# A change to a kernel

A Trainium2 kernel in raw Bass. Each change is traced through the code before it is run; then its result is given, and at the end why.

## The inputs

From the reference program:

~~~python
kernel_name = 'mk_seq_postln_d2_jaxref_r8_2346e7'
~~~

The reference program's inputs, by name, type and shape:

~~~text
L0_attn_x: float32 [4, 512, 128]
L0_attn_A_log: float32 [1, 1, 64]
L0_attn_Dmat: float32 [64, 128]
L0_attn_W_in: float32 [256, 128]
L0_attn_b_in: float32 [256]
L0_attn_W_xp: float32 [64, 128]
L0_attn_b_xp: float32 [64]
L0_attn_W_out: float32 [128, 128]
L0_attn_b_out: float32 [128]
L0_attn_gamma: float32 [128]
L0_attn_beta: float32 [128]
L0_ffn_gate_w: float32 [64, 128]
L0_ffn_gate_bias: float32 [64]
L0_ffn_Wg: float32 [64, 88, 128]
L0_ffn_Wu: float32 [64, 88, 128]
L0_ffn_Wd: float32 [64, 128, 88]
L0_ffn_Sg: float32 [176, 128]
L0_ffn_Su: float32 [176, 128]
L0_ffn_Sd: float32 [128, 176]
L1_attn_Wq: float32 [128, 128]
L1_attn_bq: float32 [128]
L1_attn_Wk: float32 [128, 128]
L1_attn_bk: float32 [128]
L1_attn_Wv: float32 [128, 128]
L1_attn_bv: float32 [128]
L1_attn_Wo: float32 [128, 128]
L1_attn_bo: float32 [128]
L1_ffn_k0: bool [256, 512]
L1_ffn_k1: bool [512, 512]
L1_ffn_k2: bool [512, 128]
L1_ffn_s0: float32 []
L1_ffn_s1: float32 []
L1_ffn_s2: float32 []
~~~

## The kernel

This version passes the check below. Parts that the changes do not touch are left out, as marked.

~~~python
from contextlib import ExitStack
import concourse.bass as bass
from concourse import mybir
P = 128
ALU = mybir.AluOpType
ACT = mybir.ActivationFunctionType
F32 = mybir.dt.float32
BF16 = mybir.dt.bfloat16
U8 = mybir.dt.uint8
U32 = mybir.dt.uint32
I32 = mybir.dt.int32
AX_X = mybir.AxisListType.X
EPS = 1e-5
ROUTED_SCALE = 2.5
HEADS = 16
# ... lines 16 to 22 stand in the diff
    T = B * L
    NT = T // P
    TB = L // P
    S = dmat.shape[0]
    E = gate_w.shape[1]
    EG = E // GROUPS
    I2 = w_gu.shape[2]
    I = I2 // 2
    KI = 96
    TILES = (NT // 2, NT // 2)
    FIRST = (0, TILES[0])
    BODY = 16
    BLOCKS = [-(-(n * P * TOP_K + E * (P - 1)) // (P * BODY)) * BODY for n in TILES]
    BODIES = [n // BODY for n in BLOCKS]
    NB = sum(BLOCKS)
    MINGLED = NT - BODIES[0] - 2
    NPAIR = NB // 2
# ... lines 40 to 44 left out
    AHEAD_ROWS = (TOP_K, TOP_K)
    HD = M // HEADS
    HG = 4
    GB = HEADS // HG
    NGR = B * GB
    SCALE = float(M) ** -0.5
# ... lines 51 to 60 left out
    MINE = TILES[0] - 2
# ... lines 62 to 74 left out
    PLACE = {chunk: n for n, chunk in enumerate(CHUNKS)}
# ... lines 76 to 90 left out
    with ExitStack() as ctx:
        def sb(name, shape, dt=F32):
            return ctx.enter_context(nc.sbuf_tensor(name, shape, dt))
        def sem(name):
            return ctx.enter_context(nc.semaphore(name))
# ... lines 96 to 106 left out
        rstd = sb("rstd", [P, NT])
        minus_half = sb("minus_half", [P, TB])
        idf = sb("idf", [P, P])
        idb = sb("idb", [P, P], BF16)
        marks = sb("marks", [P, 2], BF16)
        w_in_s = sb("w_in_s", [P, 2 * M])
        w_xp_s = sb("w_xp_s", [P, S])
        dmat_s = sb("dmat_s", [P, M])
        w_out_s = sb("w_out_s", [P, M])
        gamma_s, beta_s = sb("gamma_s", [P, 1]), sb("beta_s", [P, 1])
        b_in_s = sb("b_in_s", [P, 2])
        b_xp_s, decay = sb("b_xp_s", [P, 1]), sb("decay", [P, 1])
        b_qk_s = sb("b_qk_s", [P, 2])
        rows = sb("rows", [P, 3, M])
        bias_row = sb("bias_row", [P, E])
        gate_s = sb("gate_s", [P, E])
        sc = sb("sc", [P, NT, E])
# ... lines 124 to 143 stand in the diff
        tab = sb("tab", [1, AHEAD + NB], I32)
        dst = sb("dst", [P, NT, TOP_K])
        idx = sb("idx", [P, NT, TOP_K], U32)
        wk = sb("wk", [P, NT, TOP_K])
        wsum = sb("wsum", [P, TOP_K])
        picked = g1[:].rearrange("p t g a -> p (t g a)").rearrange("p (k e) -> p k e", e=E)
        sg = sb("sg", [P, 2, 2, I])
        hm = sb("hm", [P, 2, 2, KI])
        hmT = sb("hmT", [P, 2, 2, P])
        xbT = sb("xbT", [P, 2, 2, P])
        wsh_s = sb("wsh_s", [P, 2 * I2])
        wshd_s = sb("wshd_s", [P, 2, M])
        w_qkv_s = sb("w_qkv_s", [P, 3 * M])
        w_o_s = sb("w_o_s", [P, M])
        kb = sb("kb", [P, 2, F], U8)
        kb1 = sb("kb1", [P, FC, F], U8)
        kb2 = sb("kb2", [P, FC, M], U8)
# ... lines 161 to 167 left out
        spare = slice(half, half + 3 * TOP_K * M)
# ... lines 169 to 172 left out
        gb = big[:, 2:4].rearrange("p a (s k m) -> p (a s) k m", k=TOP_K, m=M)
        gb2 = arena[:, spare].rearrange("p (s k m) -> p s k m", k=TOP_K, m=M)
        late_slot = big[:, 1, T - TOP_K * M:T].rearrange("p (k m) -> p k m", m=M)
# ... lines 176 to 184 left out
        assert FC * L == T and 2 * hidden_parts + T <= half and 2 * hidden_parts <= E * M and hidden_parts <= 2 * T
        xp = arena[:, 0:hidden_parts].bitcast(BF16).rearrange("p (c n) -> p c n", c=NP)
        pair = big[:, 2:4].rearrange("p a n -> p (a n)")
        h1, h2 = ([a.bitcast(BF16).rearrange("p (c k n) -> p c k n", c=NP, k=FC) for a in two] for two in
                  ((arena[:, hidden_parts:2 * hidden_parts], arena[:, E * I2:E * I2 + hidden_parts]),
                   (arena[:, E * I2 + hidden_parts:E * I2 + 2 * hidden_parts], pair[:, 0:hidden_parts])))
        hid, rest = (a.rearrange("p (c n) -> p c n", c=FC) for a in (big[:, 0], arena[:, 2 * hidden_parts:2 * hidden_parts + T]))
        qf, qr, oT = (t[:].rearrange("p t e -> p (t e)").rearrange("p (o n) -> p o n", o=2) for t in (sc, ra, ch))
        parts = places[:].rearrange("p a n -> p (a n)").rearrange("p (o c n) -> p o c n", o=2, c=NP)
        vs = keep[:].rearrange("p t e -> p (t e)").rearrange("p (k m h c) -> p k m h c", k=2, m=TB, h=HG)
        mx = sb("mx", [P, 2, HG * TB])
        mr = sb("mr", [P, 2, HG * TB])
        mp = sb("mp", [P, 2, P // (HG * TB), HG * TB], BF16)
        zeros = sb("zeros", [P, 4 * M])
        mT = sb("mT", [NP * HG * TB, 2, P], BF16)
        rc = sb("rc", [P, TB, HG])
        untouched = -(-HG * L // (2 * min(I2, M)))
# ... lines 202 to 210 stand in the diff
                return gb[:, t % 4]
            return late_slot if n % 4 == 3 else gb2[:, n % 4]
        ps = ctx.enter_context(nc.psum_tensor("ps", [P, 8, 512], F32))
        xd, od = ([nc.dram_tensor(f"{n}{f}", (BLOCKS[f] * P, M), F32, kind="Internal").ap() for f in range(2)] for n in ("xd", "od"))
        scr = [nc.dram_tensor(f"scr{o}", (B, PARTS[o], HD, HEADS, L), BF16, kind="Internal").ap() for o in range(2)]
        s_idf = sem("s_idf")
        s_x = [sem(f"s_x{q}") for q in range(B)]
        s_w, s_wx, s_wo, s_we, s_wa = sem("s_w"), sem("s_wx"), sem("s_wo"), sem("s_we"), sem("s_wa")
        s_one, s_below = sem("s_one"), sem("s_below")
        s_idb, s_const, s_decay = sem("s_idb"), sem("s_const"), sem("s_decay")
        s_st, s_rstd, s_v, s_p, s_xn = sem("s_st"), sem("s_rstd"), sem("s_v"), sem("s_p"), sem("s_xn")
        s_tr, s_trs = sem("s_tr"), sem("s_trs")
        s_xz, s_xzs, s_u, s_h = sem("s_xz"), sem("s_xzs"), sem("s_u"), sem("s_h")
# ... lines 224 to 230 stand in the diff
        rows_back, comb, summed, s_wk = sem("rows_back"), sem("comb"), sem("summed"), sem("s_wk")
        xt_ready, x_copied, s_sh = sem("xt_ready"), sem("x_copied"), sem("s_sh")
        gu_ready, sg_ready, hm_ready = sem("gu_ready"), sem("sg_ready"), sem("hm_ready")
        th_ready, th_copied, d_ready, acc_done = sem("th_ready"), sem("th_copied"), sem("d_ready"), sem("acc_done")
        s_qk, s_qks, s_part, s_split = sem("s_qk"), sem("s_qks"), sem("s_part"), sem("s_split")
        s_pw = [sem(f"s_pw{o}") for o in range(2)]
        s_stk = [sem(f"s_stk{r}") for r in range(2 * GB)]
        s_blank, s_vv, s_vvs = sem("s_blank"), sem("s_vv"), sem("s_vvs")
        stack_ready = sem("stack_ready")
        s1_ready, s1_free, split_done = sem("s1_ready"), sem("s1_free"), sem("split_done")
        mT_ready, mT_copied, max_in = sem("mT_ready"), sem("mT_copied"), sem("max_in")
        s2_ready, exp_ready, pv_done = sem("s2_ready"), sem("exp_ready"), sem("pv_done")
        vs_ready, o_evac, o_turn, o_norm = sem("vs_ready"), sem("o_evac"), sem("o_turn"), sem("o_norm")
        rc_done, s_vs = sem("rc_done"), sem("s_vs")
        s_pr, s_kf, s_f, s_fs, s_out, s_r = sem("s_pr"), sem("s_kf"), sem("s_f"), sem("s_fs"), sem("s_out"), sem("s_r")
        s_fo, s_hid, s_rest, s_mid, s_xp = sem("s_fo"), sem("s_hid"), sem("s_rest"), sem("s_mid"), sem("s_xp")
        block = ctx.enter_context(nc.Block())
# ... lines 248 to 269 left out
        def _(sp):
# ... lines 271 to 273 left out
            for dst, src in ((decay[0:S], a_log), (decay[S:2 * S], a_log), (gamma_s[:], gamma), (beta_s[:], beta),
                             (w_in_s[:], w_in), (b_in_s[:], b_in)):
                sp.dma_start(dst, src).then_inc(s_w, 16)
            for dst, src in ((w_xp_s[:], w_xp), (b_xp_s[0:S], b_xp), (b_xp_s[S:2 * S], b_xp), (dmat_s[0:S], dmat),
                             (dmat_s[S:2 * S], dmat)):
                sp.dma_start(dst, src).then_inc(s_wx, 16)
            for dst, src in ((w_out_s[:], w_out), (rows[:, 0], b_out.broadcast_to([P, M])),
                             (gate_s[:], gate_w), (bias_row[:], gate_bias.broadcast_to([P, E]))):
                sp.dma_start(dst, src).then_inc(s_wo, 16)
            def clear_rows(f):
                sp.dma_start(xd[f].rearrange("(p b c) m -> p b (c m)", p=P, c=4),
                             zeros[:].unsqueeze(1).broadcast_to([P, BLOCKS[f] // 4, 4 * M])).then_inc(s_zero[f], 16)
            sp.wait_ge(s_zeros, 1)
# ... lines 287 to 292 left out
            sp.dma_start(arena[I:KI, E * I2:E * (I2 + M)].rearrange("p (a n) -> p a n", n=4 * M),
                         zeros[I:KI].unsqueeze(1).broadcast_to([KI - I, E // 4, 4 * M])).then_inc(s_we, 16)
            clear_rows(1)
            for dst, src in ((rows[:, 1], b_v.broadcast_to([P, M])), (rows[:, 2], b_o.broadcast_to([P, M])),
                             (w_qkv_s[:], w_qkv), (w_o_s[:], w_o), (b_qk_s[:], b_qk), (s_row[:], s012.broadcast_to([P, 3])),
                             (kb[:], k0.rearrange("(a p) n -> p a n", p=P)), (kb1[:], k1.rearrange("(c p) n -> p c n", p=P)),
                             (kb2[:], k2.rearrange("(c p) n -> p c n", p=P))):
                sp.dma_start(dst, src).then_inc(s_wa, 16)
            for f in range(2):
                sp.wait_ge(s_eid, f + 1)
                for c in range(COLS[f]):
                    at, n = AHEAD + f * BLOCKS[0] + P * c, min(P, BLOCKS[f] - P * c)
                    sp.dma_start(tab[0:1, at:at + n], eid[0:n, f * COLS[0] + c:f * COLS[0] + c + 1]).then_inc(s_tab, 16)
            for r in range(AHEAD_ROWS[0]):
                sp.wait_ge(s_sc[0][r], 16 * (TILES[0] * TOP_K // AHEAD_ROWS[0]))
# ... lines 308 to 312 left out
            def quad_out(r, body, dst, at):
                sp.wait_ge(acc_done, body * 8 + (2 * r + 4))
                sp.dma_start(dst[:, bass.ds(at, 1)].rearrange("p a j m -> p (a j) m"), ob[:, r]).then_inc(stq[r], 16)
            def quads(body, src, at, dst, store):
                for r in range(4):
                    quad_in(r, body, src, at + r)
                    if r >= 2:
                        quad_out(r - 2, body, dst, store + (r - 2))
                    else:
                        quad_out(r + 2, body - 1, dst, store + (r - 2))
# ... lines 323 to 331 left out
            for r in range(AHEAD_ROWS[1]):
                sp.wait_ge(s_sc[1][r], 16 * (TILES[1] * TOP_K // AHEAD_ROWS[1]))
# ... lines 334 to 347 left out
            sp.wait_ge(d_ready, NT + (BLOCKS[0] + untouched * TILES[1]) // 2)
# ... lines 349 to 382 left out
        @block.gpsimd
        def _(pool):
            pn = [0]
            def own(ins):
                pn[0] += 1
                ins.then_inc(s_p, 1)
                pool.wait_ge(s_p, pn[0])
            def rstd_of(k):
                pool.wait_ge(s_st, k + 1)
                q = k % B
                r = rstd[:, TB * q:TB * q + TB]
                own(pool.tensor_scalar(r, mv[:, TB * q:TB * q + TB, 1], EPS, None, ALU.add))
                pool.tensor_tensor(r, r, minus_half[:], ALU.pow).then_inc(s_rstd, 1)
            own(pool.memset(minus_half[:], -0.5))
            own(pool.memset(zeros[:], 0.0))
            pool.sem_inc(s_zeros, 1)
# ... lines 399 to 421 stand in the diff
            own(pool.affine_select(out=marks[:], in_=marks[:], pattern=[[0, 2]], compare_op=ALU.is_ge, fill=0.0, base=-KM,
                                   channel_multiplier=1))
            pool.sem_inc(s_below, 1)
            for q in range(B, 2 * B):
# ... lines 426 to 434 stand in the diff
                        if n >= flying:
                            pool.wait_ge(s_sc[f][n % flying], 16 * (n // flying))
                        pool.indirect_dma_start(out=xd[f], out_offset=bass.IndirectOffsetOnAxis(ap=idx[:, t, k:k + 1], axis=0),
                                                in_=xt[:, t], in_offset=None).then_inc(s_sc[f][n % flying], 16)
            own(pool.memset(vs, 0.0))
            own(pool.memset(vs[:, :, :, :, HD:HD + 1], 1.0))
            pool.sem_inc(s_vs, 1)
            def bring(f, t, slot, first=0, last=TOP_K):
                for k in range(first, last):
                    if t >= 1:
                        pool.wait_ge(g_in[k], 16 * t)
                    pool.indirect_dma_start(out=slot[:, k], out_offset=None, in_=od[f],
                                            in_offset=bass.IndirectOffsetOnAxis(ap=idx[:, t, k:k + 1], axis=0)).then_inc(g_in[k], 16)
            def landed(t):
                for k in range(TOP_K):
                    pool.wait_ge(g_in[k], 16 * (t + 1))
            def sum_rows(t):
# ... lines 452 to 454 left out
                own(pool.tensor_tensor(slot, slot, wk[:, t].unsqueeze(2).broadcast_to([P, TOP_K, M]), ALU.mult))
                for n in (4, 2, 1):
                    own(pool.tensor_tensor(slot[:, 0:n], slot[:, 0:n], slot[:, n:2 * n], ALU.add))
                own(pool.tensor_tensor(tmp[:, t], slot[:, 0], xb[:, t], ALU.add))
# ... lines 459 to 462 left out
            for t in range(TILES[0]):
                if t >= 4:
                    pool.wait_ge(comb, TOP_K * (t - 3))
# ... lines 466 to 472 left out
                bring(0, t, gb[:, t % 4], 5, TOP_K)
# ... lines 474 to 478 left out
            bring(1, FIRST[1], back_slot(FIRST[1]))
            rstd_of(2 * B + 1)
            for t in range(FIRST[1] + 1, NT):
# ... lines 482 to 484 left out
                bring(1, t, back_slot(t), 2, TOP_K)
                sum_rows(t - 1)
            sum_rows(NT - 1)
            def qk_parts(b):
                for o in range(2):
                    pool.wait_ge(s_qks, 2 * b + o + 1)
                    own(pool.tensor_tensor(qr[:, o], qf[:, o], parts[:, o, 0], ALU.subtract))
                    own(pool.tensor_copy(parts[:, o, 1], qr[:, o]))
                    pool.tensor_tensor(parts[:, o, 2], qr[:, o], parts[:, o, 1], ALU.subtract).then_inc(s_part, 1)
# ... lines 494 to 498 left out
            own(pool.tensor_scalar(upper, kb[:, 0], 2.0, None, ALU.mult))
            own(pool.tensor_scalar(lower, kb[:, 1], 2.0, None, ALU.mult))
            own(pool.tensor_tensor(w0, upper, lower, ALU.subtract))
            own(pool.tensor_scalar(w1, kb1[:], 2.0, -1.0, ALU.mult, ALU.add))
            own(pool.tensor_scalar(w2, kb2[:], 2.0, -1.0, ALU.mult, ALU.add))
            pool.tensor_scalar(s_row[:, 0:2], s_row[:, 0:2], 2.0, None, ALU.mult).then_inc(s_kf, 1)
            pool.wait_ge(s_xn, 3 * B)
            pool.tensor_tensor(xb[:], xt[:], rows[:, 2:3].broadcast_to([P, NT, M]), ALU.add).then_inc(s_xb, 1)
            for q in range(3 * B, 4 * B - 1):
                rstd_of(q)
            for n, (b, layer, c) in enumerate(CHUNKS[:-1]):
# ... lines 510 to 515 left out
            for a, (lo, hi) in enumerate(ENDS):
# ... lines 517 to 520 left out
        def _(act):
# ... lines 522 to 527 left out
            def turned(k, dst, **how):
                act.wait_ge(s_tr, k + 1)
                act.activation(dst, ps[:, k % B, :], ACT.Identity, **how).then_inc(s_trs, 1)
            for b in range(B):
                turned(b, xT[:, L * b:L * b + L], scale=gamma_s[:], bias=beta_s[:])
            for o, (dst, f) in enumerate(((xpT, ACT.Silu), (zT, ACT.Sigmoid))):
                for b in range(B):
                    act.wait_ge(s_xz, B * o + b + 1)
                    act.activation(dst[:, b], ps[:, 4 + b, :], f, bias=b_in_s[:, o:o + 1]).then_inc(s_xzs, 1)
            for a in range(2):
# ... lines 538 to 540 left out
                act.activation(sc[:, NT // 2 * a:NT // 2 * (a + 1), :], ps[:, 4 + a, :].rearrange("p (t e) -> p t e", e=E),
# ... lines 542 to 549 left out
            def act_pair(s, u, earlier=0, beside=None):
# ... lines 551 to 558 left out
                if beside is not None:
                    beside(s)
# ... lines 561 to 585 left out
            def blank(i, o):
                top, at = ((P, 0), (KI, E * I2))[o]
                cols = HG * L // 2
                ins = act.activation(arena[64:top, at + cols * i:at + cols * i + cols], marks[64:top].bitcast(F32).broadcast_to([top - 64, cols]), ACT.Copy)
# ... lines 590 to 593 left out
            act.wait_ge(d_ready, NT + (BLOCKS[0] + untouched * TILES[1]) // 2)
            def beside(s):
                what, b = WITH_PAIRS.get(s, ("", 0))
                if what == "x":
                    turn_in(b, beside_pairs(s))
                elif what:
                    qk_in(b, "qk".index(what), beside_pairs(s))
            for s in range(EARLY, NPAIR + DN):
                act_pair(s, s % 8, 0, beside)
# ... lines 603 to 635 left out
            def hidden(n, cols=slice(0, L)):
                b, layer, c = CHUNKS[n]
                act.wait_ge(s_f, n + 1)
                act.activation((h1, h2)[layer][b % 2][:, 0, c, cols], ps[:, n % FC, cols], ACT.Relu, scale=s_row[:, layer:layer + 1])
                if n >= FC:
                    act.wait_ge(s_rest, n - FC + 1)
                act.activation(hid[:, n % FC, cols], ps[:, n % FC, cols], ACT.Relu, scale=s_row[:, layer:layer + 1]).then_inc(s_hid, 1)
            def act_group(i, k):
                for mt in range(1, TB):
                    if isinstance(i, int) and i == 0 and mt == 1:
                        act.wait_ge(summed, TILES[0] - MINE)
# ... lines 647 to 667 left out
            act.wait_ge(comb, TOP_K * MINE)
# ... lines 669 to 685 left out
            for lo, hi in ENDS:
                hidden(len(CHUNKS) - 1, slice(lo, hi))
        @block.vector
        def _(v):
            vn = [0]
            def own(ins):
                vn[0] += 1
                ins.then_inc(s_v, 1)
                v.wait_ge(s_v, vn[0])
# ... lines 695 to 701 left out
            def normalise(dst, src, k):
# ... lines 703 to 705 left out
                for t in range(TB * q, TB * q + TB):
                    ins = v.tensor_scalar(dst[:, t], src[:, t], mv[:, t, 0:1], rstd[:, t:t + 1], ALU.subtract, ALU.mult)
                ins.then_inc(s_xn, 1)
            v.memset(dst[0:1], 1.0).then_inc(s_one, 1)
            own(v.memset(cnt[:, 0:2], 0.0))
# ... lines 711 to 722 left out
            for j in range(B // 2):
                v.wait_ge(s_u, 2 * j + 2)
                own(v.tensor_scalar(uT[:, j], ps[:, j, :], b_xp_s[:], None, ALU.add))
                v.tensor_tensor_scan(hT[:, j], decay[:].broadcast_to([P, L]), uT[:, j], 0.0, ALU.mult, ALU.add).then_inc(s_h, 1)
            for b in range(B):
                v.wait_ge(s_y, b + 1)
                v.wait_ge(s_xzs, B + b + 1)
                v.tensor_tensor(ysT[:, :, b], ps[:, 4 + b, :], zT[:, b], ALU.mult).then_inc(s_ys, 1)
            def add_mixer(q):
                v.wait_ge(s_yo, q + 1)
                own(v.scalar_tensor_tensor(out=tmp[:, TB * q:TB * q + TB], in0=xt[:, TB * q:TB * q + TB], scalar=2.0,
                                           in1=ps[:, q].rearrange("p (t m) -> p t m", m=M), op0=ALU.mult, op1=ALU.add))
# ... lines 735 to 737 left out
            normalise(xt, tmp, B)
            normalise(xt, tmp, B + 1)
            add_mixer(2)
            add_mixer(3)
            v.wait_ge(s_const, 1)
            def shared(t):
                if t < NT:
                    v.wait_ge(sg_ready, t + 1)
                    v.tensor_tensor(hm[:, t % 2, :, 0:I], sg[:, t % 2], ps[:, 2 + t % 2, I2:2 * I2].rearrange("p (a i) -> p a i", a=2),
                                    ALU.mult).then_inc(hm_ready, 1)
                if t >= 2:
                    v.wait_ge(d_ready, t - 1)
                    v.tensor_tensor(xb[:, t - 2], ps[:, 6 + t % 2, 0:M], xt[:, t - 2], ALU.add).then_inc(s_sh, 1)
            def route(f):
                def beside(*steps):
                    if f == 1:
                        for t in steps:
# ... lines 755 to 761 stand in the diff
                c4 = fch.rearrange("p t (g a) -> p t g a", a=EG)
                m1, m2, m3, m4 = g1[:, ts], g2[:, ts], g3[:, ts], g4[:, ts]
                v.tensor_tensor(m1, c4[:, :, :, 0:4], c4[:, :, :, 4:8], ALU.max)
                own(v.tensor_tensor(m2, c4[:, :, :, 0:4], c4[:, :, :, 4:8], ALU.min))
                beside(0)
                r4, q4 = (a[:, :, 0:2 * GROUPS].rearrange("p t (g a) -> p t g a", a=2) for a in (fra, frb))
                v.tensor_tensor(m3, m1[:, :, :, 0:2], m1[:, :, :, 2:4], ALU.max)
                v.tensor_tensor(r4, m1[:, :, :, 0:2], m1[:, :, :, 2:4], ALU.min)
                own(v.tensor_tensor(q4, m2[:, :, :, 0:2], m2[:, :, :, 2:4], ALU.max))
                own(v.tensor_tensor(m4, r4, q4, ALU.max))
                beside(1)
                first, second, third = fra[:, :, 32:40], fra[:, :, 40:48], fra[:, :, 48:56]
                v.tensor_tensor(first, m3[:, :, :, 0], m3[:, :, :, 1], ALU.max)
                v.tensor_tensor(second, m3[:, :, :, 0], m3[:, :, :, 1], ALU.min)
                own(v.tensor_tensor(third, m4[:, :, :, 0], m4[:, :, :, 1], ALU.max))
# ... lines 777 to 856 stand in the diff
            own(v.tensor_scalar(cnt[:], cnt[:], ROUTED_SCALE, None, ALU.mult))
            own(v.tensor_tensor(rb[:], ra[:], cnt[:].unsqueeze(2).broadcast_to([P, NT, E]), ALU.mult))
            def weights_of(t, step):
                ts = bass.ds(t, 1)
                if step == 0:
                    v.tensor_tensor(picked, ch[:, ts].broadcast_to([P, TOP_K, E]),
                                    dst[:, ts].rearrange("p t k -> p (t k)").unsqueeze(2).broadcast_to([P, TOP_K, E]), ALU.is_equal).then_inc(s_wk, 1)
                    return
                v.wait_ge(s_wk, t * 4 + step)
                if step == 1:
                    v.tensor_tensor(picked, picked, rb[:, ts].broadcast_to([P, TOP_K, E]), ALU.mult).then_inc(s_wk, 1)
                elif step == 2:
                    v.tensor_reduce(wsum[:], picked, AX_X, ALU.add).then_inc(s_wk, 1)
                else:
                    v.tensor_copy(wk[:, ts].rearrange("p t k -> p (t k)"), wsum[:]).then_inc(s_wk, 1)
            def dve_pair(s, u):
                static = isinstance(s, int)
                if not static or GU <= s < NPAIR + GU:
                    v.wait_ge(sg_ready, s + (NT - GU + 1))
                    v.tensor_tensor(hm[:, (u - GU) % 2, :, 0:I], sg[:, (u - GU) % 2],
                                    ps[:, 2 + (u - GU) % 2, 0:2 * I2].rearrange("p (a i) -> p a i", a=2)[:, :, I:I2], ALU.mult).then_inc(hm_ready, 1)
# ... lines 878 to 880 left out
            def dve_body(t, s0, back=None):
                for u in range(8):
                    dve_pair(s0 + u, u)
                    if back is not None:
                        add_row(back, u)
                    if u % 2:
                        weights_of(t, u // 2)
            def add_row(t, k):
                if k >= 1:
                    v.wait_ge(comb, t * TOP_K + k)
                ts = bass.ds(t, 1)
                v.scalar_tensor_tensor(out=tmp[:, ts], in0=gb[:, bass.ds(t % 4, 1), k], scalar=wk[:, ts, k], in1=(tmp if k else xb)[:, ts],
                                       op0=ALU.mult, op1=ALU.add).then_inc(comb, 1)
# ... lines 894 to 898 left out
            def qk_part(b, o, step):
                if step == 0:
                    v.wait_ge(s_qks, 2 * b + o + 1)
                    v.tensor_tensor(qr[:, o], qf[:, o], parts[:, o, 0], ALU.subtract).then_inc(s_split, 1)
# ... lines 903 to 906 left out
                else:
                    v.tensor_tensor(parts[:, o, 2], qr[:, o], parts[:, o, 1], ALU.subtract).then_inc(s_part, 1)
# ... lines 909 to 912 left out
            for s in range(EARLY, NPAIR):
# ... lines 914 to 920 left out
                if s == EARLY:
                    v.wait_ge(comb, TOP_K * TB)
# ... lines 923 to 930 left out
            def v_in(b, bank):
                v.wait_ge(s_vv, b + 1)
                v.tensor_tensor(vt[:, GB * b:GB * b + GB].rearrange("p g m c -> p m g c"),
                                ps[:, bank].rearrange("p (m g c) -> p m g c", m=TB, g=GB),
                                rows[:, 1:2].rearrange("p a (g c) -> p a g c", g=GB).broadcast_to([P, TB, GB, HG * HD]),
                                ALU.add).then_inc(s_vvs, 1)
            def row_max(i, k, h, a):
                v.wait_ge(s1_ready, 2 * HG * i + (2 * h + a + 1))
                v.tensor_reduce(mx[:, k, TB * h + 2 * a:TB * h + 2 * a + 2], ps[:, 2 * a:2 * a + 2, :], AX_X,
# ... lines 940 to 945 left out
            def norm_out(i, k, step):
# ... lines 947 to 952 left out
                dst = otg[:, bass.ds(i // GB, 1), :, bass.ds(i % GB, 1), :].rearrange("p b m g (h c) -> p (b m) (g h) c", h=HG)
                v.tensor_tensor(dst, turnedv[:, :, :, 0:HD], rc[:].unsqueeze(3).broadcast_to([P, TB, HG, HD]),
                                ALU.mult).then_inc(o_norm, 1)
            def split_max(i, k, step):
                nm, r = mx[:, k], mr[:, k]
                if step == 0:
# ... lines 959 to 961 left out
                    v.scalar_tensor_tensor(out=mp[:, k, 0], in0=nm, scalar=-1.0, in1=zeros[:, 0:HG * TB], op0=ALU.mult, op1=ALU.add).then_inc(s_r, 1)
                elif step == 1:
                    v.wait_ge(s_r, 3 * i + 1)
                    v.scalar_tensor_tensor(out=r, in0=nm, scalar=-1.0, in1=mp[:, k, 0], op0=ALU.mult, op1=ALU.subtract).then_inc(s_r, 1)
# ... lines 966 to 968 left out
                else:
                    v.wait_ge(s_r, 3 * i + 3)
                    v.tensor_tensor(mp[:, k, 2], r, mp[:, k, 1], ALU.subtract).then_inc(split_done, 1)
            def dve_group(i, k):
                ahead = not isinstance(i, int) or i + 2 < NGR
                after = not isinstance(i, int) or i + 1 < NGR
                for h in range(HG):
                    for a in range(2):
# ... lines 977 to 980 left out
                        if isinstance(i, int):
# ... lines 982 to 985 left out
                            for b, i0 in ((1, 0), (2, 4)):
                                for n, place in enumerate(PARTS_AT):
# ... lines 988 to 1006 left out
            for h in range(HG):
                for a in range(2):
                    row_max(1, 1, h, a)
                    if h == 1 and a == 0:
                        v.wait_ge(summed, TILES[0] - MINE)
# ... lines 1012 to 1021 left out
            def add_x(q):
                v.wait_ge(s_pr, q + 1)
                own(v.tensor_tensor(tmp[:, TB * q:TB * q + TB], ps[:, q if q < B - 1 else 7].rearrange("p (t m) -> p t m", m=M),
                                    xb[:, TB * q:TB * q + TB], ALU.add))
                stats(tmp, q)
            def mlp_input(q):
                v.wait_ge(s_trs, INPUTS[q])
                cols = slice(L * q, L * q + L)
                own(v.tensor_tensor(qr[:, q % 2], xT[:, cols], xp[:, 0, cols], ALU.subtract))
                own(v.tensor_copy(xp[:, 1, cols], qr[:, q % 2]))
                v.tensor_tensor(xp[:, 2, cols], qr[:, q % 2], xp[:, 1, cols], ALU.subtract).then_inc(s_xp, 1)
            def last_part(n, a=0, cols=slice(0, L)):
# ... lines 1034 to 1036 left out
                v.tensor_tensor(h[:, 2, c, cols], rest[:, n % FC, cols], h[:, 1, c, cols], ALU.subtract).then_inc(s_fs, 1)
            def first_rest(n, a=0, cols=slice(0, L)):
# ... lines 1039 to 1042 left out
                v.tensor_tensor(rest[:, n % FC, cols], hid[:, n % FC, cols], (h1, h2)[layer][b % 2][:, 0, c, cols],
                                ALU.subtract).then_inc(s_rest, 1)
# ... lines 1045 to 1048 left out
            def add_mlp(q):
# ... lines 1050 to 1055 left out
                for a, src in enumerate(made):
                    cols = slice(TB * q + n * a, TB * q + n * a + n)
                    ins = v.scalar_tensor_tensor(out=tmp[:, cols], in0=src, scalar=s_row[:, 2:3], in1=xt[:, cols], op0=ALU.mult, op1=ALU.add)
# ... lines 1059 to 1102 left out
            first_rest(n, 0, slice(*ENDS[0]))
            first_rest(n, 1, slice(*ENDS[1]))
            last_part(n, 0, slice(*ENDS[0]))
            last_part(n, 1, slice(*ENDS[1]))
# ... lines 1107 to 1109 left out
        def _(pe):
# ... lines 1111 to 1139 left out
            for q in range(B):
                pe.matmul(ps[:, q, :], dst[0:1].rearrange("p t k -> p (t k)"), rows[0:1, 0:1].broadcast_to([1, TB, M]), start=True, stop=False)
# ... lines 1142 to 1148 left out
            def shared_expert():
                pe.wait_ge(s_we, 16 * 6)
                pe.wait_ge(s_lgs, 2)
                pe.wait_ge(s_idx, 1)
# ... lines 1153 to 1161 left out
                        pe.wait_ge(th_copied, t - 1)
                        if t >= 4:
                            pe.wait_ge(s_sh, t - 3)
                        for a in range(2):
                            ins = pe.matmul(ps[:, 6 + t % 2, 0:M], hmT[0:KI, t % 2, a], wshd_s[0:KI, a], start=(a == 0), stop=(a == 1))
                        ins.then_inc(d_ready, 1)
                pe.wait_ge(s_sh, NT)
            for f in range(2):
                for b in range(2 * f, 2 * f + 2):
                    pe.wait_ge(s_xn, B + b + 1)
                    turn(B + b, lambda t: xt[:, t])
                for t in range(HT):
                    if t % TB == 0:
                        pe.wait_ge(s_trs, B + 2 * f + t // TB + 1)
                    ins = pe.matmul(ps[:, 4 + f, E * t:E * t + E], xT[:, P * (HT * f + t):P * (HT * f + t) + P], gate_s[:],
                                    start=True, stop=True)
                ins.then_inc(s_lg, 1)
# ... lines 1179 to 1191 stand in the diff
                    pe.wait_ge(th_copied, s + (NT - DN + 1))
                    pe.wait_ge(acc_done, s - (DN - 1))
                    if copied is not None:
                        copied(s - 1)
                    for a in range(2):
                        ins = pe.matmul(ps[:, 6 + (u - DN) % 2, M * a:M * a + M], hmT[0:KI, (u - DN) % 2, a],
                                        wd_s[0:KI, bass.ds(expert(2 * (u - DN) + a), 1), :].rearrange("p a n -> p (a n)"), start=True, stop=True)
                    ins.then_inc(d_ready, 1)
                if beside is not None:
                    beside(s)
                if not static or TH <= s < NPAIR + TH:
                    pe.wait_ge(hm_ready, s + (NT - TH + 1))
                    for a in range(2):
                        ins = pe.transpose(ps[0:KI, 4 + (u - TH) % 2, P * a:P * a + P], hm[:, (u - TH) % 2, a], idf[:])
                    ins.then_inc(th_ready, 1)
                if not static or GU <= s < NPAIR + GU:
                    pe.wait_ge(x_copied, s - (GU - 1))
# ... lines 1209 to 1221 left out
            def pe_pairs(first, s0, pairs, beside=None, copied=None, last=None):
# ... lines 1223 to 1230 left out
                for u in range(pairs):
                    later = pairs == 8 and u in (1, 3, 5)
                    pe_pair(s0 + u, u, lambda b: ids[b], (lambda: load_ids(u // 2)) if later else None, beside, copied)
                    if last is not None:
                        last(s0 + u)
            pe.wait_ge(s_tab, 16 * sum(COLS))
            pe.wait_ge(s_idx, 2)
# ... lines 1238 to 1242 left out
            def turn_in(b, dst):
                pe.wait_ge(s_xn, 2 * B + b + 1)
                for t in range(TB):
                    ins = pe.transpose(dst[:, P * t:P * t + P], xt[:, TB * b + t], idf[:])
                ins.then_inc(s_tr, 1)
            def q_or_k(b, o, dst):
                pe.wait_ge(s_trs, 2 * B + b + 1)
                pe.wait_ge(s_qks, 2 * b + o)
                pe.matmul(dst, w_qkv_s[:, M * o:M * o + M], xT[:, L * b:L * b + L], start=True, stop=True).then_inc(s_qk, 1)
            def beside(s):
                what, b = WITH_PAIRS.get(s, ("", 0))
                if what:
                    pe.wait_ge(acc_done, s - (DN - 2))
                if what == "x":
                    turn_in(b, beside_pairs(s))
                elif what:
                    q_or_k(b, "qk".index(what), beside_pairs(s))
# ... lines 1260 to 1265 left out
            for body in range(EARLY // 8, EARLY // 8 + 2):
                pe_pairs(body * BODY, body * 8, 8, beside, beside_copied)
            def v_in(b, bank):
# ... lines 1269 to 1271 left out
                for t in range(TB):
                    ins = pe.matmul(ps[:, bank, P * t:P * t + P], xT[:, L * b + P * t:L * b + P * t + P], w_qkv_s[:, 2 * M:3 * M],
                                    start=True, stop=True)
                ins.then_inc(s_vv, 1)
            def head(i, h):
                if isinstance(i, int):
                    return slice(HG * (i % (2 * GB)) + h, HG * (i % (2 * GB)) + h + 1)
# ... lines 1279 to 1373 left out
            def out_in(b, dst):
                pe.wait_ge(o_norm, GB * (b + 1))
                for t in range(TB):
                    ins = pe.transpose(dst[:, P * t:P * t + P], ot[:, TB * b + t], idf[:])
                ins.then_inc(s_tr, 1)
            def project(b, dst):
                pe.wait_ge(s_trs, OUTS[b])
                for t in range(TB):
                    ins = pe.matmul(dst[:, P * t:P * t + P], xT[:, L * b + P * t:L * b + P * t + P], w_o_s[:], start=True, stop=True)
                ins.then_inc(s_pr, 1)
            def mlp_input(b, dst):
                pe.wait_ge(s_xn, 3 * B + b + 1)
                for t in range(TB):
                    ins = pe.transpose(dst[:, P * t:P * t + P], xt[:, TB * b + t], idf[:])
# ... lines 1388 to 1504 left out
~~~

## The check

Each version is built for the chip and then run in the instruction-level simulator with its race detector on. The run must end, and the outputs must be finite and agree with the reference within bounds. A version can fail by a data race, a semaphore race, a deadlock, NaN or inf, wrong values, a read of memory that it has not written, or a refusal by the build. The simulator fills memory that was never written with NaN and refuses most reads of bytes that still belong to an earlier tile. The race detector takes semaphore waits and drains, with what follows from them, as order. Queue order serves between TensorE's matmuls and transposes, except in the row-tile case below; on another engine it does not order a compute instruction's write after an earlier compute instruction's read, whatever the distance. It also counts as data races, when nothing orders them, two engines on one PSUM bank and 32-partition quadrant, reads included; two matmuls from different row tiles of one tiling mode into one bank and quadrant; and two Pool instructions in which different Q7 cores both read or both write the same 16 partitions, the cores being counted from each operand's start partition. A wait on an engine's compute instruction covers its earlier compute instructions. Most reads of SBUF or PSUM bytes last written under another tensor's name are refused, padding included.

## Change 1, to the kernel above

~~~diff
--- before.py
+++ after.py
@@ -16,7 +16,9 @@
 GROUPS = 8
 GROUPS_KEPT = 4
 TOP_K = 8
-TO_WHOLE = 12582912.0
+WHOLE_BLOCKS = 1.5 * 2.0 ** 30
+TAKEN = -(2.0 ** 126)
+CHOSEN = 2.0 ** 20
 def build(nc, x, a_log, dmat, w_in, b_in, w_xp, b_xp, w_out, b_out, gamma, beta,
           gate_w, gate_bias, w_gu, w_d, w_sh, w_shd, w_qkv, b_qk, b_v, w_o, b_o, k0, k1, k2, s012, ident, out):
     B, L, M = x.shape
@@ -124,20 +126,19 @@
         ch = sb("ch", [P, NT, E])
         ra = sb("ra", [P, NT, E])
         rb = sb("rb", [P, NT, E])
-        gs = sb("gs", [P, NT, GROUPS])
+        gs = sb("gs", [P, NT, GROUPS + GROUPS_KEPT])
+        gk = sb("gk", [P, NT, GROUPS + GROUPS_KEPT])
+        best, four = sb("best", [P, NT, 8]), sb("four", [P, NT, 8])
         g1, g2 = sb("g1", [P, NT, GROUPS, 4]), sb("g2", [P, NT, GROUPS, 4])
         g3, g4 = sb("g3", [P, NT, GROUPS, 2]), sb("g4", [P, NT, GROUPS, 2])
         top = sb("top", [P, NT, 8])
         cnt = sb("cnt", [P, NT])
-        before = sb("before", [P, GROUPS, GROUPS])
         keep = sb("keep", [P, NT, E])
         places = sb("places", [P, 3, E * NT], BF16)
-        selb, incb, exb = ([places[:, i, E * FIRST[f]:E * (FIRST[f] + TILES[f])].rearrange("p (e t) -> p e t", t=TILES[f])
-                            for f in range(2)] for i in range(3))
-        keep2 = [sb(f"keep2{f}", [P, E, TILES[f]], BF16) for f in range(2)]
+        selb = [places[:, 0, E * FIRST[f]:E * (FIRST[f] + TILES[f])].rearrange("p (t e) -> p t e", e=E) for f in range(2)]
         tri, onesb = sb("tri", [P, P], BF16), sb("onesb", [P, P], BF16)
-        ones_e = sb("ones_e", [P, E])
-        nblk, endb, baserow = sb("nblk", [P, E]), sb("endb", [P, E]), sb("baserow", [P, E])
+        back = sb("back", [P, E])
+        rows_of, ends = sb("rows_of", [P, E]), sb("ends", [P, E + 1])
         bnum = sb("bnum", [P, 2])
         ecmp = sb("ecmp", [P, E])
         eidf, eid = sb("eidf", [P, sum(COLS)]), sb("eid", [P, sum(COLS)], I32)
@@ -202,9 +203,6 @@
         assert untouched * TILES[1] <= BLOCKS[1] - BODY
         def beside_pairs(s):
             return ps[:, 6 + (s + 1) % 2, :]
-        def banks_of(f):
-            banks = -(-E * TILES[f] // 512)
-            return [slice(E // banks * c, E // banks * (c + 1)) for c in range(banks)]
         def back_slot(t):
             n = t - FIRST[1]
             if n < 0:
@@ -224,7 +222,8 @@
         s_y, s_ys, s_yo, s_xb = sem("s_y"), sem("s_ys"), sem("s_yo"), sem("s_xb")
         s_lg, s_lgs = sem("s_lg"), sem("s_lgs")
         s_zero = [sem(f"s_zero{f}") for f in range(2)]
-        s_zeros, s_cum, s_pos, s_idx, s_eid, s_tab = (sem(n) for n in ("s_zeros", "s_cum", "s_pos", "s_idx", "s_eid", "s_tab"))
+        s_zeros, s_sel, s_total, s_pos, s_first, s_idx, s_eid, s_tab = (
+            sem(n) for n in ("s_zeros", "s_sel", "s_total", "s_pos", "s_first", "s_idx", "s_eid", "s_tab"))
         ld, stq = ([sem(f"{n}{r}") for r in range(4)] for n in ("ld", "stq"))
         s_sc = [[sem(f"s_sc{f}{r}") for r in range(AHEAD_ROWS[f])] for f in range(2)]
         g_in = [sem(f"g_in{r}") for r in range(TOP_K)]
@@ -399,23 +398,20 @@
             own(pool.memset(mp[:], 0.0))
             own(pool.memset(hm[:], 0.0))
             own(pool.memset(hmT[:], 0.0))
-            own(pool.memset(keep[:], 1.0))
-            own(pool.memset(keep[:, :, 0:1], 0.0))
+            own(pool.memset(gs[:], TAKEN))
+            own(pool.memset(four[:], TAKEN))
+            own(pool.memset(back[:], -WHOLE_BLOCKS))
+            own(pool.memset(ends[:], 0.0))
             for q in range(B):
                 rstd_of(q)
-            for f in range(2):
-                own(pool.memset(keep2[f][:], 1.0))
-                own(pool.memset(keep2[f][:, :, 0:1], 0.0))
             own(pool.memset(tri[:], 1.0))
             own(pool.affine_select(out=tri[:], in_=tri[:], pattern=[[1, P]], compare_op=ALU.is_ge, fill=0.0, base=-1,
                                    channel_multiplier=-1))
+            own(pool.affine_select(out=tri[:], in_=tri[:], pattern=[[1, P]], compare_op=ALU.not_equal, fill=CHOSEN, base=0,
+                                   channel_multiplier=-1))
             own(pool.memset(onesb[:], 1.0))
-            own(pool.memset(ones_e[:], 1.0))
             own(pool.memset(tab[:], 0))
-            own(pool.iota(bnum[:], [[P, 2]], base=0, channel_multiplier=1, allow_small_or_imprecise_dtypes=True))
-            own(pool.memset(before[:], 1.0))
-            own(pool.affine_select(out=before[:], in_=before[:], pattern=[[1, GROUPS], [-1, GROUPS]], compare_op=ALU.is_ge,
-                                   fill=0.0, base=-1, channel_multiplier=0))
+            own(pool.iota(bnum[:], [[P * P, 2]], base=0, channel_multiplier=P, allow_small_or_imprecise_dtypes=True))
             pool.sem_inc(s_const, 1)
             own(pool.memset(arena[KI:P, E * I2:E * I2 + half], 0.0))
             own(pool.memset(marks[:], 1.0))
@@ -426,9 +422,11 @@
                 rstd_of(q)
             for f in range(2):
                 pool.wait_ge(s_zero[f], 16)
-                pool.wait_ge(s_idx, f + 1)
                 pool.wait_ge(s_xn, B + 2 * f + 2)
+                pool.wait_ge(s_first, f + 1)
                 for t in range(FIRST[f], FIRST[f] + TILES[f]):
+                    if t == FIRST[f] + 1:
+                        pool.wait_ge(s_idx, f + 1)
                     for k in range(TOP_K):
                         n = TOP_K * (t - FIRST[f]) + k
                         flying = AHEAD_ROWS[f]
@@ -755,7 +753,9 @@
                             shared(t)
                 n = TILES[f]
                 ts = slice(FIRST[f], FIRST[f] + n)
-                fsc, fch, fra, frb, fkeep, fgs, fcnt = sc[:, ts], ch[:, ts], ra[:, ts], rb[:, ts], keep[:, ts], gs[:, ts], cnt[:, ts]
+                fsc, fch, fra, frb = sc[:, ts], ch[:, ts], ra[:, ts], rb[:, ts]
+                fgs, fgk = gs[:, ts, 0:GROUPS], gk[:, ts, 0:GROUPS]
+                tiles = range(FIRST[f], FIRST[f] + n)
                 v.wait_ge(s_wo, 16 * 4)
                 v.wait_ge(s_lgs, f + 1)
                 own(v.tensor_tensor(fch, fsc, bias_row[:].unsqueeze(1).broadcast_to([P, n, E]), ALU.add))
@@ -777,80 +777,57 @@
                 beside(2)
                 own(v.tensor_tensor(second, second, third, ALU.max))
                 own(v.tensor_tensor(fgs, first, second, ALU.add))
-                a4 = fra.rearrange("p t (g j) -> p t g j", j=GROUPS)
-                b4 = frb.rearrange("p t (g j) -> p t g j", j=GROUPS)
-                other = fgs.unsqueeze(2).broadcast_to([P, n, GROUPS, GROUPS])
-                mine = fgs.unsqueeze(3).broadcast_to([P, n, GROUPS, GROUPS])
-                v.tensor_tensor(a4, other, mine, ALU.is_gt)
                 beside(3)
-                own(v.tensor_tensor(b4, other, mine, ALU.is_equal))
+                for t in tiles:
+                    ins = v.max(best[:, t], gs[:, t, 0:GROUPS])
+                own(ins)
                 beside(4)
-                own(v.tensor_tensor(b4, b4, before[:].unsqueeze(1).broadcast_to([P, n, GROUPS, GROUPS]), ALU.mult))
+                own(v.tensor_copy(four[:, ts, 0:GROUPS_KEPT], best[:, ts, 0:GROUPS_KEPT]))
                 beside(5)
-                own(v.tensor_tensor(fra, fra, frb, ALU.add))
+                for t in tiles:
+                    ins = v.match_replace(gk[:, t], four[:, t], gs[:, t], TAKEN)
+                own(ins)
                 beside(6)
-                own(v.tensor_reduce(fgs, a4, AX_X, ALU.add))
-                own(v.tensor_scalar(fgs, fgs, float(GROUPS_KEPT), None, ALU.is_lt))
-                own(v.tensor_tensor(c4, c4, fgs.unsqueeze(3).broadcast_to([P, n, GROUPS, EG]), ALU.mult))
+                own(v.tensor_scalar(fgk, fgk, TAKEN, None, ALU.is_equal))
+                own(v.tensor_tensor(c4, c4, fgk.unsqueeze(3).broadcast_to([P, n, GROUPS, EG]), ALU.mult))
                 beside(7)
-                for t in range(FIRST[f], FIRST[f] + n):
+                for t in tiles:
                     ins = v.max(top[:, t], ch[:, t])
                 own(ins)
                 beside(8)
-                eighth = top[:, ts, 7:8].broadcast_to([P, n, E])
-                v.tensor_tensor(fra, fch, eighth, ALU.is_gt)
                 beside(9)
-                own(v.tensor_tensor(frb, fch, eighth, ALU.is_equal))
+                for t in tiles:
+                    ins = v.match_replace(rb[:, t], top[:, t], ch[:, t], TAKEN)
+                own(ins)
                 beside(10)
-                own(v.tensor_reduce(fcnt, fra, AX_X, ALU.add))
                 beside(11)
-                own(v.tensor_scalar(fcnt, fcnt, -1.0, float(TOP_K), ALU.mult, ALU.add))
-                own(v.tensor_tensor_scan(fch.rearrange("p t e -> p (t e)"), fkeep.rearrange("p t e -> p (t e)"),
-                                         frb.rearrange("p t e -> p (t e)"), 0.0, ALU.mult, ALU.add))
-                beside(12)
-                own(v.tensor_tensor(fch, fch, fcnt.unsqueeze(2).broadcast_to([P, n, E]), ALU.is_le))
-                beside(13)
-                own(v.tensor_tensor(frb, frb, fch, ALU.mult))
-                beside(14)
-                own(v.tensor_tensor(selb[f].rearrange("p e t -> p t e"), fra, frb, ALU.add))
-                beside(15)
-                beside(16)
-                own(v.tensor_tensor_scan(incb[f].rearrange("p e t -> p (e t)"), keep2[f][:].rearrange("p e t -> p (e t)"),
-                                         selb[f].rearrange("p e t -> p (e t)"), 0.0, ALU.mult, ALU.add))
-                v.tensor_tensor(exb[f], incb[f], selb[f], ALU.subtract).then_inc(s_cum, 1)
-                beside(17)
-                own(v.tensor_tensor(fra, fra, frb, ALU.add))
-                v.wait_ge(s_pos, f + 1)
-                own(v.tensor_scalar(nblk[:], ps[:, 6 + f, 0:E], 1.0 / P, (P - 1) / (2.0 * P), ALU.mult, ALU.add))
-                own(v.tensor_scalar(nblk[:], nblk[:], TO_WHOLE, None, ALU.add))
-                own(v.tensor_scalar(nblk[:], nblk[:], -TO_WHOLE, None, ALU.add))
-                own(v.tensor_tensor_scan(endb[:], ones_e[:], nblk[:], 0.0, ALU.mult, ALU.add))
-                own(v.tensor_tensor(baserow[:], endb[:], nblk[:], ALU.subtract))
-                own(v.tensor_scalar(baserow[:], baserow[:], float(P), 1.0, ALU.mult, ALU.add))
-                banks = banks_of(f)
-                for c, es in enumerate(banks):
-                    width = es.stop - es.start
-                    ins = v.tensor_tensor(fch[:, :, es].rearrange("p t e -> p e t"),
-                                          ps[:, 4 + f + c, 0:width * n].rearrange("p (e t) -> p e t", t=n),
-                                          baserow[:, es].unsqueeze(2).broadcast_to([P, width, n]), ALU.add)
-                own(ins)
-                own(v.tensor_tensor(fch, fch, fra, ALU.mult))
-                for t in range(FIRST[f], FIRST[f] + n):
-                    ins = v.max(dst[:, t], ch[:, t])
-                own(ins)
-                v.tensor_scalar(idx[:, ts], dst[:, ts], -1.0, None, ALU.add).then_inc(s_idx, 1)
+                v.tensor_scalar(selb[f], frb, TAKEN, None, ALU.is_equal).then_inc(s_sel, 1)
                 if f == 0:
                     normalise(xt, tmp, B + 2)
                     normalise(xt, tmp, B + 3)
+                beside(12, 13, 14, 15, 16, 17)
+                v.wait_ge(s_total, f + 1)
+                own(v.tensor_scalar(rows_of[:], ps[:, 6 + f, 0:E], (P - 1) / 2.0, WHOLE_BLOCKS, ALU.add, ALU.add))
+                own(v.tensor_tensor_scan(ends[:, 1:E + 1], back[:], rows_of[:], 0.0, ALU.add, ALU.add))
+                v.wait_ge(s_pos, f + 1)
+                own(v.tensor_tensor(fch, ps[:, 4 + f, 0:n * E].rearrange("p (t e) -> p t e", e=E),
+                                    ends[:, 0:E].unsqueeze(1).broadcast_to([P, n, E]), ALU.add))
+                own(v.max(dst[:, FIRST[f]], ch[:, FIRST[f]]))
+                v.tensor_scalar(idx[:, FIRST[f]], dst[:, FIRST[f]], -CHOSEN, None, ALU.add).then_inc(s_first, 1)
+                for t in tiles[1:]:
+                    ins = v.max(dst[:, t], ch[:, t])
+                own(ins)
+                rest_of = slice(FIRST[f] + 1, FIRST[f] + n)
+                v.tensor_scalar(idx[:, rest_of], dst[:, rest_of], -CHOSEN, None, ALU.add).then_inc(s_idx, 1)
                 for c in range(COLS[f]):
                     col = slice(f * COLS[0] + c, f * COLS[0] + c + 1)
-                    own(v.tensor_scalar(ecmp[:], endb[:], bnum[:, c:c + 1], None, ALU.is_le))
+                    own(v.tensor_scalar(ecmp[:], ends[:, 1:E + 1], bnum[:, c:c + 1], None, ALU.is_le))
                     own(v.tensor_reduce(eidf[:, col], ecmp[:], AX_X, ALU.add))
                     own(v.tensor_scalar(eid[:, col], eidf[:, col], float(E - 1), None, ALU.min))
                 v.sem_inc(s_eid, 1)
             route(0)
             route(1)
-            own(v.tensor_tensor(ra[:], ra[:], sc[:], ALU.mult))
+            own(v.scalar_tensor_tensor(out=ra[:], in0=rb[:], scalar=TAKEN, in1=sc[:], op0=ALU.is_equal, op1=ALU.mult))
             own(v.tensor_reduce(cnt[:], ra[:], AX_X, ALU.add))
             own(v.tensor_scalar(cnt[:], cnt[:], 1e-20, None, ALU.add))
             own(v.reciprocal(cnt[:], cnt[:]))
@@ -1179,13 +1156,16 @@
                 if f == 1:
                     shared_expert()
                 pe.wait_ge(s_const, 1)
-                pe.wait_ge(s_cum, f + 1)
-                for c, es in enumerate(banks_of(f)):
-                    cols = slice(es.start * TILES[f], es.stop * TILES[f])
-                    bank = ps[:, 4 + f + c, 0:cols.stop - cols.start]
-                    pe.matmul(bank, tri[:], selb[f].rearrange("p e t -> p (e t)")[:, cols], start=True, stop=False)
-                    pe.matmul(bank, onesb[:], exb[f].rearrange("p e t -> p (e t)")[:, cols], start=False, stop=True)
-                pe.matmul(ps[:, 6 + f, 0:E], onesb[:], incb[f][:, :, TILES[f] - 1], start=True, stop=True).then_inc(s_pos, 1)
+                pe.wait_ge(s_sel, f + 1)
+                n = TILES[f]
+                for t in range(n):
+                    ins = pe.matmul(ps[:, 6 + f, 0:E], onesb[:], selb[f][:, t], start=(t == 0), stop=(t == n - 1))
+                ins.then_inc(s_total, 1)
+                bank = ps[:, 4 + f, 0:n * E].rearrange("p (t e) -> p t e", e=E)
+                pe.matmul(bank, tri[:], selb[f], start=True, stop=False)
+                for t in range(n - 1):
+                    ins = pe.matmul(bank[:, t + 1:n], onesb[:], selb[f][:, t:t + 1].broadcast_to([P, n - 1 - t, E]), start=False, stop=(t == n - 2))
+                ins.then_inc(s_pos, 1)
             def pe_pair(s, u, expert, load=None, beside=None, copied=None):
                 static = isinstance(s, int)
                 if not static or DN <= s:
~~~

### Trace

Step 1, hunks in order.
- Constants: `TO_WHOLE` is replaced by `WHOLE_BLOCKS`, `TAKEN` and `CHOSEN`.
- Buffers: `gs` widens to 12 columns. `gk`, `best`, `four`, `back`, `rows_of` and `ends` are new. `before`, `keep2`, `ones_e`, `nblk`, `endb` and `baserow` go. `selb` becomes (t e).
- `banks_of` goes.
- Semaphores: `s_cum` goes; `s_sel`, `s_total` and `s_first` come.
- Pool setup: new memsets, a diagonal of 2^20 in `tri`, and `bnum` scaled by P.
- Pool scatter: `s_first` before the first tile, `s_idx` before the second.
- DVE `route`: group and expert choice by `max` and `match_replace`, new row arithmetic, `normalise` moved earlier, `beside(12..17)` grouped.
- `ra` is computed from `rb`.
- PE: totals into bank 6+f, then positions into bank 4+f.

Step 2, sizes. `c4[:, :, :, 4:8]` gives EG = 8 and E = 64. The 512-column banks give L = 512, TB = 4, B = 4, NT = 16 and TILES = (8, 8). `ps[:, 4 + f, 0:n * E]` is 512 fp32, exactly one bank. Per partition, about 3.3 KB is removed and about 2.8 KB added, so SBUF shrinks. There are two more semaphores net.

Step 3, group choice. Are all bytes written first? `gs[:]` and `four[:]` are set to TAKEN by owned Pool memsets before `pool.sem_inc(s_const, 1)`, and DVE passes `v.wait_ge(s_const, 1)` before `route`. `v.max(best[:, t], gs[:, t, 0:GROUPS])` has 8 inputs and yields 8 sorted values. Four of them go to `four[..0:4]`; entries 4..7 stay TAKEN. `match_replace` on 12 columns replaces one occurrence per value. The four TAKEN values find columns 8..11 and rewrite them with the same number, so exactly four real groups become TAKEN. Ties go to the lower index, as `before` used to arrange. `is_equal` on -2^126, exact in fp32, gives 1 for the kept groups. `gk` is fully written before it is read.

Step 4, expert choice. `match_replace(rb[:, t], top[:, t], ch[:, t], TAKEN)` marks eight entries. The old rule took everything above the eighth value plus the first equal ones, which is the same set. `rb` previously held `q4`; its read was `own(v.tensor_tensor(m4, r4, q4, ...))`, so the overwrite is ordered. `selb` gets 1.0 or 0.0 in bf16, exact.

Step 5, rounding. In [2^30, 2^31) fp32 spacing is 128. Count 0 gives 63.5, rounded to 0. Count 1 gives 64.5, rounded to 128. Count 128 gives 191.5, rounded to 128. Count 129 gives 192.5, rounded to 256. No tie occurs, since a half always remains. The scan computes (-W + state) + (W + r). State is a multiple of 128 up to 16320 rounded, so -W + state stays above 2^30 in magnitude and is exact. The result is the running end in rows. `ends[:, 0]` is 0 from the Pool memset, so `ends[:, 0:E]` holds the starts and `ends[:, 1:E+1]` the ends.

Step 6, positions. `tri[k, m]` is 1 for m > k. The second select keeps entries where m - k differs from 0 and fills 2^20 otherwise, exact in bf16. The first matmul gives rows before in this tile plus 2^20 when chosen. For t = 0, columns 1..7 gain tile 0's column sums; for t = 3, columns 4..7; for t = 6, only column 7. Tile 7 thus receives tiles 0..6. Sums below 2^21 are exact integers. `start=True` covers the whole bank, so every later addition finds its bit set. The stop flag lies on the last slice only; the PSUM page of the Trainium skill says `last_mm` has no observable effect. The broadcast moving operand is at most 448 columns.

Step 7, destinations. Chosen entries are at least 2^20; the rest are below about 18000. `max` returns the eight chosen ones, and subtracting CHOSEN gives zero-based rows, equal to the former base + 1 - 1. `weights_of` compares `ch` with `dst`, both still carrying 2^20, so matches stay unique. `ra` uses `rb == TAKEN` before `rb` is rewritten, with owned instructions between.

Step 8, block owners. `bnum` is 128p + 16384c, the starting row of block p + 128c. `ends <= bnum` in rows is the old block comparison times 128. BLOCKS is 128 per half, COLS 1. The iota step 16384 fits 16 bits.

Step 9, PE and DVE waits. Could f = 1 deadlock? PE runs `shared_expert()`, which ends at `pe.wait_ge(s_sh, NT)`, before waiting for `s_sel` 2. DVE issues `beside(12, ..., 17)` before `v.wait_ge(s_total, f + 1)`; `shared(17)` supplies the sixteenth `s_sh`. `shared_expert` itself needs `s_idx` 1, already given by route(0). PE's f = 1 transposes need `s_xn` 8, supplied by the `normalise` calls in route(0). Those depend on Pool's `rstd_of` for B to 2B-1, which stand before Pool's wait for `s_first`. No cycle remains.

Step 10, PSUM. After `s_total`, DVE reads bank 6+f while PE writes bank 4+f: 6 against 4, then 7 against 5. DVE's bank 4+f read waits for `s_pos`. PE's next writes after f = 0 are banks 2 and 3 and bank 5, and the shared expert's banks follow `pe.wait_ge(s_idx, 1)`, after both DVE reads. For f = 1, bank 7's earlier DVE reads are covered by `s_sh`, and bank 5's transposes were copied before the final `d_ready`. For f = 0, DVE's earlier reads of banks 4..7 precede `s_sel`.

Step 11, same-engine hazards on DVE. `rows_of` and `ends` are rewritten in f = 1 after owned reads. The unowned `selb` instruction reads `frb`; `rb` is next written after many owns. The unowned `idx` instruction reads `dst[:, FIRST]`, and the following `max` calls write other tiles. `normalise` writes `xt` tiles last read on DVE by an owned `add_mixer`.

Step 12, Pool scatter. Tile FIRST waits for `s_first`, whose increment sits on the write of that `idx` slice. The later tiles wait for `s_idx` at `t == FIRST[f] + 1`, and their bytes are disjoint from the slice in flight. Increments of both semaphores come from DVE alone, in order. `keep` now serves only as `vs`, which Pool still fills before `s_vs`.

Step 13, weighing. No fault was found. The riskiest new access is the early scatter of the first tile's `idx`, closed by `pool.wait_ge(s_first, f + 1)` with the `s_idx` wait for the others. Next is the grouped `beside` calls, closed by their place ahead of the `s_total` wait. What is left is builder acceptance of the new operand forms and the unseen lines. The forecast is a pass.

Verdict before the run: it passes the check (chance of passing: 87 in 100).

### Result

The version passed the check. It also gave the right result on a Trainium2 chip.

## Why change 1 passed

A near version deadlocked:

~~~text
DeadlockException: Deadlock detected!
simulate(): machine quiescent with 22 timeline(s) still parked — deadlock:
  core 0 I-2222: parked on SemWait { wait: SyncWait { sync_type: semaphore, id: 184, ant_name: Some("th_ready"), wait_mode: sem_ge_imm, wait_value: Some(15), wait_reg: None }, receive_overhead_ns: 8 }
  core 0 I-3796: parked on SemWait { wait: SyncWait { sync_type: semaphore, id: 136, ant_name: Some("s_total"), wait_mode: sem_ge_imm, wait_value: Some(2), wait_reg: None }, receive_overhead_ns: 7 }
[cut]
~~~

From that version to this one:

~~~diff
--- before.py
+++ after.py
@@ -806,16 +806,11 @@
                     normalise(xt, tmp, B + 2)
                     normalise(xt, tmp, B + 3)
-                beside(12)
-                beside(13)
+                beside(12, 13, 14, 15, 16, 17)
                 v.wait_ge(s_total, f + 1)
                 own(v.tensor_scalar(rows_of[:], ps[:, 6 + f, 0:E], (P - 1) / 2.0, WHOLE_BLOCKS, ALU.add, ALU.add))
-                beside(14)
                 own(v.tensor_tensor_scan(ends[:, 1:E + 1], back[:], rows_of[:], 0.0, ALU.add, ALU.add))
-                beside(15)
-                beside(16)
                 v.wait_ge(s_pos, f + 1)
                 own(v.tensor_tensor(fch, ps[:, 4 + f, 0:n * E].rearrange("p (t e) -> p t e", e=E),
                                     ends[:, 0:E].unsqueeze(1).broadcast_to([P, n, E]), ALU.add))
-                beside(17)
                 own(v.max(dst[:, FIRST[f]], ch[:, FIRST[f]]))
                 v.tensor_scalar(idx[:, FIRST[f]], dst[:, FIRST[f]], -CHOSEN, None, ALU.add).then_inc(s_first, 1)
~~~

The place that could most easily have broken is the second pass of `route`. For `f == 1` the TensorE stream runs `shared_expert()` before the totals matmuls, and that function ends in `pe.wait_ge(s_sh, NT)` with NT = 16. `s_sh` rises only inside `shared(t)` for t >= 2, so `shared(17)` gives the sixteenth increment. `s_total` can therefore reach 2 only after VectorE has issued all the steps.

This version issues `beside(12, 13, 14, 15, 16, 17)` before `v.wait_ge(s_total, f + 1)`.

The near version stopped at `beside(13)` before that wait. `shared(0)` to `shared(13)` raise `hm_ready` to 14, so only 14 transposes can raise `th_ready`. The message shows one instruction parked on `th_ready` at 15 and another on `s_total` at 2. The second is likely VectorE; the first is likely the consumer of tile 14's transpose. The fifteenth needs `shared(14)`, which stood behind the `s_total` wait.

The deciding rule comes from the code: an engine's stream does not pass its own wait, so every increment the other engine needs must be issued ahead of it. For `f == 0` `beside` does nothing and `shared_expert()` is not called, so the same order is harmless there.

The trace in hindsight. The forecast was right. Step 9 decided it: it followed `pe.wait_ge(s_sh, NT)` back to `shared(17)`, and the near version's message confirms that dependence. Recounted: `s_sh` gets 16 increments from t = 2 to 17; 3328 bytes leave and 2820 arrive in step 2; rows reach at most 8192 + 8128 = 16320; fp32 spacing at 1.5 * 2^30 is 128. The pass settles builder acceptance of the broadcast matmul operand and the 12-column `match_replace`. Step 8's COLS of 1 and the bank use of the shared expert in step 10 lean partly on left-out lines.

To carry over. When a wait on another engine's result is moved or added among interleaved steps, count the increments that the other engine needs before it produces that result, and check that all of them are issued ahead of the wait, on each pass of the loop separately.
